# A change to a kernel

A Trainium2 kernel in raw Bass. Each change is traced through the code before it is run; then its result is given, and at the end why.

## The inputs

From the reference program:

~~~python
kernel_name = 'mk_prb_d1_jaxref_r8_0e9f28'
_drawn_inputs = setup_inputs
def setup_inputs(seed: int=0):
    np.random.seed(seed)
    _w = jnp.asarray
    def _L0_attn_setup():
        import jax, jax.numpy as jnp
        import numpy as np
        N_EMBD = 128
        N_HEAD = 16
        HEAD_DIM = N_EMBD // N_HEAD
        LATENT_DIM = N_EMBD // 2
        B, T = (4, 256)
        key = jax.random.key(seed)
        ks = jax.random.split(key, 5)
        def init(k, fan_in, fan_out):
            bound = 1.0 / np.sqrt(fan_in)
            return jax.random.uniform(k, (fan_in, fan_out), jnp.float32, -bound, bound)
        return {'x': jax.random.normal(ks[0], (B, T, N_EMBD), jnp.float32), 'Wc_down': init(ks[1], N_EMBD, LATENT_DIM), 'Wq_up': init(ks[2], LATENT_DIM, N_EMBD), 'Wkv_up': init(ks[3], LATENT_DIM, 2 * HEAD_DIM), 'Wc_proj': init(ks[4], N_EMBD, N_EMBD)}
    _L0_attn_in = _L0_attn_setup()
    def _L0_ffn_setup():
        import jax, jax.numpy as jnp
        import numpy as np
        B, S, D = (2, 256, 128)
        E, K, DFF = (8, 2, 4 * 128)
        EPS_GATE = 1e-08
        EPS_LN = 1e-05
        key = jax.random.key(seed)
        ks = jax.random.split(key, 4)
        scaled = lambda k, shape, fan: jax.random.normal(k, shape, jnp.float32) / np.sqrt(fan).astype(np.float32)
        return {'x': jax.random.normal(ks[0], (B, S, D), jnp.float32), 'Wg': scaled(ks[1], (D, E), D), 'bg': jnp.zeros((E,), jnp.float32), 'W1': scaled(ks[2], (E, D, DFF), D), 'b1': jnp.zeros((E, DFF), jnp.float32), 'W2': scaled(ks[3], (E, DFF, D), DFF), 'b2': jnp.zeros((E, D), jnp.float32), 'gamma': jnp.ones((D,), jnp.float32), 'beta': jnp.zeros((D,), jnp.float32)}
    _L0_ffn_in = _L0_ffn_setup()
    _d = {'L0_attn_x': _L0_attn_in['x'], 'L0_attn_Wc_down': _L0_attn_in['Wc_down'], 'L0_attn_Wq_up': _L0_attn_in['Wq_up'], 'L0_attn_Wkv_up': _L0_attn_in['Wkv_up'], 'L0_attn_Wc_proj': _L0_attn_in['Wc_proj'], 'L0_ffn_Wg': _L0_ffn_in['Wg'], 'L0_ffn_bg': _L0_ffn_in['bg'], 'L0_ffn_W1': _L0_ffn_in['W1'], 'L0_ffn_b1': _L0_ffn_in['b1'], 'L0_ffn_W2': _L0_ffn_in['W2'], 'L0_ffn_b2': _L0_ffn_in['b2'], 'L0_ffn_gamma': _L0_ffn_in['gamma'], 'L0_ffn_beta': _L0_ffn_in['beta']}
    _x0 = _d['L0_attn_x']
    _d['L0_attn_x'] = jax.random.normal(jax.random.fold_in(jax.random.key(seed), 1), (16, 512, 128), dtype=_x0.dtype)
    del _x0
    return _d
def setup_inputs(seed=0):
    import zlib
    import numpy as np
    out = dict(_drawn_inputs(seed))
    spreads = {'L0_ffn_bg': (0.0, 0.435),
     'L0_ffn_b1': (0.0, 0.8),
     'L0_ffn_b2': (0.0, 0.605),
     'L0_ffn_gamma': (1.0, 0.6),
     'L0_ffn_beta': (0.0, 0.8)}
    factors = {'L0_attn_Wc_down': 3.915,
     'L0_attn_Wq_up': 8.0,
     'L0_attn_Wkv_up': 3.992,
     'L0_attn_Wc_proj': 3.981}
    for name, (base, spread) in spreads.items():
        noise = np.random.default_rng([zlib.crc32(name.encode()), seed]).standard_normal(out[name].shape)
        drawn = base * np.exp(spread * noise) if base else spread * noise
        out[name] = jnp.asarray(drawn.astype(out[name].dtype))
    for name, factor in factors.items():
        out[name] = (out[name] * factor).astype(out[name].dtype)
    return out
~~~

## The kernel

This version passes the check below. Parts that the changes do not touch are left out, as marked.

~~~python
from contextlib import ExitStack
import concourse.bass as bass
from concourse import mybir
F32 = mybir.dt.float32
F32R = mybir.dt.float32r
BF16 = mybir.dt.bfloat16
ALU = mybir.AluOpType
ACT = mybir.ActivationFunctionType
AX_X = mybir.AxisListType.X
P = 128
D = 128
NB = 16
T = 512
TT = T // P
NT = NB * TT
H = 16
DH = D // H
LAT = 64
G = 4
NJ = H // G
NSTEP = NB * NJ
E = 8
F = 512
FC = F // P
NC = E * FC
SCALE = 1.0 / float(DH) ** 0.5
EPS_LN = 1e-5
EPS_GATE = 1e-8
C_ID = 0
C_CAUSAL = C_ID + P
C_CAUSALT = C_CAUSAL + P
C_NEGQ = C_CAUSALT + P
C_NEGK = C_NEGQ + 1
C_ONEK = C_NEGK + 1
C_HALF = C_ONEK + 1
C_MONE = C_HALF + TT
C_LESS = C_MONE + NT
C_END = C_LESS + E * E
R_MAX = 3 * DH
MX_UNITS = ((0, 0, 4), (1, 0, 2), (1, 2, 2)) + tuple((i, g, 1) for i in (2, 3) for g in range(G))
EX_UNITS = tuple((i, g, 1) for i in (0, 1) for g in range(G)) + ((2, 0, 2), (2, 2, 2), (3, 0, 4))
NU = len(MX_UNITS)
assert len(EX_UNITS) == NU
RING = 3
EX_DONE = tuple(1 + max(w for w in range(NU) if EX_UNITS[w][0] == i) for i in range(TT))
def bank_freed(w):
    before = [v - NU for v in range(NU) if v % RING == w % RING] + [v for v in range(w) if v % RING == w % RING]
    return before[-1] + 1
ROW_DMAS = 16 * 2 * TT
LW2 = 2
def build(nc, x, wcd, wqu, wkvu, wcp, wg, bg, w1, b1, w2, b2, gamma, beta, const, selc, resid, out):
    with ExitStack() as ctx:
        def sb(name, shape, dt=F32, scope=ctx):
            return scope.enter_context(nc.sbuf_tensor(name, shape, dt))
        def sem(name):
            return ctx.enter_context(nc.semaphore(name))
# ... lines 57 to 77 left out
        A = lambda name, shape, dt=F32: sb(name, shape, dt, scope_a)
# ... lines 79 to 93 left out
        xn = A("xn", [P, 2, T])
        xh = A("xh", [P, 2, T], F32R)
        xl = A("xl", [P, 2, T], F32R)
# ... lines 97 to 100 left out
        rank = A("rank", [P, NT, E])
        kpad = A("kpad", [P, 2, G, T], F32R)
        kh = A("kh", [P, T], F32R)
        kvs = A("kvs", [P, T])
        vv = A("vv", [P, 2, TT, 32])
        qs = A("qs", [P, 4, T], F32R)
        qh = A("qh", [P, 2, T], F32R)
# ... lines 108 to 114 left out
        nmh_r = A("nmh_r", [P, G * TT], F32R)
        ms = A("ms", [2 * G * TT, 2, P], F32R)
        wraw = A("wraw", [P, 2, F])
        cmp = A("cmp", [P, 2, T])
        scope_a.close()
        scope_b = ExitStack()
        B = lambda name, shape, dt=F32: sb(name, shape, dt, scope_b)
        zh = B("zh", [P, 2, T], F32R)
        zl = B("zl", [P, 2, T], F32R)
        selcw = B("selcw", [P, E * P])
# ... lines 125 to 140 left out
        ps = ctx.enter_context(nc.psum_tensor("ps", [P, 8, T], F32))
        PS_MX, PS_EX, PS_PV, PS_MISC = 0, RING, 2 * RING, 2 * RING + 1
        misc = ps[:, PS_MISC, :]
# ... lines 144 to 149 left out
        names = ("const_b", "wcdT_ps", "wcdT", "fold_ps", "fold", "wst0", "wst", "wsth", "wstl", "wgh", "wgl", "kz",
                 "kone", "vz", "vone", "b1_ps", "b1T", "b2h", "b2l",
                 "stat", "mv", "veps", "rstd", "xn", "xT_ps", "xT", "xh0", "xl0", "lg_ps", "lgT", "lt_ps", "lt",
                 "rt", "rexp", "rp", "cw", "wh", "wl",
                 "xh", "xl", "kv_ps", "kh", "kvs", "kpad", "v_ps", "v", "q_ps", "qh", "qs", "mx_ps", "mx", "nm1",
                 "nm", "mT_ps", "mT", "ex_ps", "ex", "pv", "pvs", "pvT_ps", "rden", "y", "yT_ps", "yT",
                 "c_ps", "xo",
                 "cz", "selr", "zh", "zl", "cwst", "ct_ps", "cws", "cb_ps", "cwb", "h_ps", "hf", "hh_a", "hh_d", "hl",
                 "y_ps", "yw", "fadd", "ft_ps", "fst", "fmv", "fve", "frs", "fz", "fg", "fb", "fo", "zero")
        s = {n: sem(f"s_{n}") for n in names}
        s_passed = sem("s_passed")
        s_mrow = [sem(f"s_mrow{i}") for i in range(4)]
        s_out = [sem(f"s_out{i}") for i in range(2)]
        x_v = x.rearrange("b (i p) d -> b p i d", p=P)
        out_v = out.rearrange("b (i p) d -> b p i d", p=P)
        resid_v = resid.rearrange("b (i p) d -> b p i d", p=P)
        def seq_rows(view, b):
            return view[b, :, :, :] if isinstance(b, int) else \
                view[bass.ds(b, 1), :, :, :].rearrange("a p i d -> p (a i) d")
        def stage(it, u, lag, n_all, unroll, per=1):
            assert (u - lag) % per == 0
            n = it * (unroll // per) + (u - lag) // per
            if isinstance(it, int) and not 0 <= n < n_all:
                return None
            return n
        def trips(eng, body, head=1):
            for it in range(head):
                body(it)
            with eng.Fori(head, NB // 2 - 1) as it:
                body(it)
            body(NB // 2 - 1)
        def loops(eng, body, lags, n_steps, unroll, head=1):
            total = -(-(n_steps + max(lags)) // unroll)
            full = n_steps // unroll
            for it in range(head):
                body(it)
            with eng.Fori(head, full) as it:
                body(it)
            for it in range(full, total):
                body(it)
        block = ctx.enter_context(nc.Block())
        LAG0 = dict(x=0, xT=1, lg=2, lt=3)
        LAGA = dict(kv=0, v=1, q=1, mx=2, m=3, ex=4, pv3=5, pvT=5, yT=10, c=11)
        XSLOT = {0: ("kv", 0), 1: ("v", 1), 2: ("yT", 10), 3: ("c", 11)}
        def a_idx(it, u, what):
            per = 4 if what in ("kv", "v", "yT", "c") else 1
            return stage(it, u, LAGA[what], NB if per == 4 else NSTEP, 8, per)
        def a_par(u, what):
            per = 4 if what in ("kv", "v", "yT", "c") else 1
            return (u - LAGA[what]) // per
        def plain(eng):
            eng.sem_inc(s_passed, 1)
        def pair(b, it, u, what):
            return b // 2 if isinstance(b, int) else it + a_par(u, what) // 2
        def misc_freed(it, u, slot):
            order = ("q", "m", "pvT", "x")
            at = u * 4 + order.index(slot)
            while True:
                at -= 1
                pu, ps_ = at // 4, order[at % 4]
                if isinstance(it, int) and 8 * it + pu < 0:
                    return [(s["lt"], NB)]
                what = XSLOT[pu % 4][0] if ps_ == "x" else ps_
                n = a_idx(it, pu, what)
                if n is None:
                    continue
                return {"q": [(s["qs"], n + 1)], "m": [(s["mT"], n + 1)], "pvT": [(s["y"], n + 1)],
                        "kv": [(s["kpad"], n + 1), (s["kvs"], n + 1)], "v": [(s["v"], n + 1)],
                        "yT": [(s["yT"], n + 1)], "c": [(s["xo"], n + 1)]}[what]
        @block.sync
        def _(sp):
# ... lines 221 to 232 left out
            def load_w(k):
                e = k // 2
                if k >= 2:
                    sp.wait_ge(s["wl"], k - 1)
                if k % 2 == 0:
                    sp.dma_start(wraw[:, 0, :], w1[e, :, :]).then_inc(ld["w1"], 16)
                else:
                    sp.dma_start(wraw[:, 1, :].rearrange("p (c d) -> p c d", c=FC),
                                 w2[e, :, :].rearrange("(c p) d -> p c d", p=P)).then_inc(ld["w2"], 16)
            def rows(par):
                return xin[:, par, :].rearrange("p (i d) -> p i d", i=TT)
            for par in range(2):
                sp.dma_start(rows(par), seq_rows(x_v, par)).then_inc(s_x[par], 16)
            with sp.Fori(1, NB // 2) as it:
                for par in range(2):
                    sp.wait_ge(s["xn"], it * 2 + par - 1)
                    sp.dma_start(rows(par), seq_rows(x_v, it * 2 + par)).then_inc(s_x[par], 16)
            sp.wait_ge(s["xn"], NB)
            def body(it):
                for u in range(8):
# ... lines 253 to 260 left out
                                sp.dma_start(qs[R_MAX + r:P:32, r4, bass.ts(i, P)].bitcast(F32),
                                             ms[r * G * TT + i:(r + 1) * G * TT:TT, a_par(u, "m") % 2, :].bitcast(F32))\
                                    .then_inc(s_mrow[r4], 16)
                    if u % 4 == 2:
                        b = a_idx(it, u, "yT")
                        if b is not None:
                            par = a_par(u, "yT") % 2
                            if not (isinstance(b, int) and b < 2):
                                sp.wait_ge(s_xr[par], pair(b, it, u, "yT") * 16)
                            sp.dma_start(rows(par), seq_rows(x_v, b)).then_inc(s_xa[par], 16)
                    if u % 4 == 3:
# ... lines 272 to 282 left out
            def body_b(it):
                for par in range(2):
                    b = it * 2 + par
                    if not (isinstance(b, int) and b < 2):
                        sp.wait_ge(s["fo"], b - 1)
                    sp.dma_start(rows(par), seq_rows(resid_v, b)).then_inc(s_xb[par], 16)
                    if not (isinstance(b, int) and b == 0):
                        store(b - 1, (par + 1) % 2)
            def store(b, par):
                sp.wait_ge(s["fo"], b + 1)
                sp.dma_start(seq_rows(out_v, b), fo[:, par, :].rearrange("p (i d) -> p i d", i=TT))\
                    .then_inc(s_out[par], 16)
# ... lines 295 to 299 left out
        def _(pe):
            def mm3(o, ah, al, bh, bl, start=True, stop=True, skip=False):
                pe.matmul(o, ah, bh, start=start, stop=False, skip_group_check=skip)
                pe.matmul(o, ah, bl, start=False, stop=False, skip_group_check=skip)
                return pe.matmul(o, al, bh, start=False, stop=stop, skip_group_check=skip)
# ... lines 305 to 314 left out
            def body0(it):
                for u in range(2):
# ... lines 317 to 325 left out
                    if b is not None:
                        par = (u - 2) % 2
                        pe.wait_ge(s["xl0"], b + 1)
                        if not (isinstance(it, int) and 2 * it + u == 2):
                            pe.wait_ge(s["lgT"], b)
                        mm3(ps[0:E, 4, :], wgh[:, :], wgl[:, :], xh[:, par, :], xl[:, par, :]).then_inc(s["lg_ps"], 1)
                    b = stage(it, u, LAG0["lt"], NB, 2)
                    if b is not None:
# ... lines 334 to 342 left out
            pe.wait_ge(s["const_b"], 2)
            pe.wait_ge(s["kone"], 1)
            pe.wait_ge(s["vone"], 1)
            pe.wait_ge(s["b1T"], 1)
            def misc_wait(it, u, slot):
                for sm, v in misc_freed(it, u, slot):
                    pe.wait_ge(sm, v)
            def body(it):
                for u in range(8):
                    n_mx, n_ex = a_idx(it, u, "mx"), a_idx(it, u, "ex")
                    first = isinstance(it, int) and it == 0
                    def units(w):
                        masks = []
                        if n_mx is not None:
                            i, g0, gn = MX_UNITS[w]
                            cols = (i + 1) * P
                            r4, kb = a_par(u, "mx") % 4, (a_par(u, "mx") // 4) % 2
                            if w == 0:
                                pe.wait_ge(s["qs"], n_mx + 1)
                            if not (first and n_mx == 0 and w < RING):
                                pe.wait_ge(s["mx"], n_mx * NU + bank_freed(w))
                            o = ps[:, PS_MX + w % RING, :]
                            for h in range(gn):
                                pe.matmul(o[:, h * cols:(h + 1) * cols], qs[:, r4, bass.ts(i, P)],
                                          kpad[:, kb, g0 + h, 0:cols], start=(h == 0), stop=False,
                                          skip_group_check=True)
                                masks.append((o[:, h * cols + i * P:(h + 1) * cols], causal_b, h == gn - 1, "mx_ps"))
                        if n_ex is not None:
                            i, g0, gn = EX_UNITS[w]
                            cols = T - i * P
                            r4, kb = a_par(u, "ex") % 4, (a_par(u, "ex") // 4) % 2
                            if w == 0:
                                pe.wait_ge(s_mrow[r4], (n_ex // 4 + 1) * ROW_DMAS if isinstance(n_ex, int) else
                                           (it * 2 + a_par(u, "ex") // 4 + 1) * ROW_DMAS)
                            if not (first and n_ex == 0 and w < RING):
                                pe.wait_ge(s["ex"], n_ex * NU + bank_freed(w))
                            o = ps[:, PS_EX + w % RING, :]
                            for h in range(gn):
                                pe.matmul(o[:, h * cols:(h + 1) * cols], kpad[:, kb, g0 + h, bass.ts(i, P)],
                                          qs[:, r4, i * P:T], start=(h == 0), stop=False, skip_group_check=True)
                                masks.append((o[:, h * cols:h * cols + P], causal_t, h == gn - 1, "ex_ps"))
                        for o, mask, last, done in masks:
                            mm = pe.matmul(o, ident_b[:, :], mask[:, :], start=False, stop=last,
                                           skip_group_check=True)
                            if last:
                                mm.then_inc(s[done], 1)
                    def pv(i, what="ex"):
                        n = a_idx(it, u, what)
                        if n is None:
                            return
                        vb = (a_par(u, what) // 4) % 2
                        if i == 0 and not (isinstance(n, int) and n == 0):
                            pe.wait_ge(s["pvs"], n)
                        pe.wait_ge(s["ex"], n * NU + EX_DONE[i])
                        for g in range(G):
                            mm = pe.matmul(ps[32 * g:32 * g + 32, PS_PV, i * P:T], vv[:, vb, i, :],
                                           pp[:, i % 2, g, 0:T - i * P], start=(i == 0), stop=(i == TT - 1))
                        mm.then_inc(s["pv"], 1)
                    def q_proj():
                        n = a_idx(it, u, "q")
                        if n is None:
                            return
                        misc_wait(it, u, "q")
                        j, kb = a_par(u, "q") % 4, (a_par(u, "q") // 4) % 2
                        mm3(misc, wsth[:, j, :], wstl[:, j, :], xh[:, kb, :], xl[:, kb, :]).then_inc(s["q_ps"], 1)
                    def max_rows():
                        n = a_idx(it, u, "m")
                        if n is None:
                            return
                        misc_wait(it, u, "m")
                        pe.wait_ge(s["nm"], n + 1)
                        pe.transpose(misc[0:2 * G * TT, 0:P], nmhl[:, a_par(u, "m") % 2, :], ident)\
                            .then_inc(s["mT_ps"], 1)
                    def pv_turn():
                        n = a_idx(it, u, "pvT")
                        if n is None:
                            return
                        misc_wait(it, u, "pvT")
                        pe.wait_ge(s["pvs"], n + 1)
                        for i in range(TT):
                            t = pe.transpose(misc[:, bass.ts(i, P)], pvs[:, bass.ts(i, P)], ident)
                        t.then_inc(s["pvT_ps"], 1)
                    def extra():
                        what, _ = XSLOT[u % 4]
                        n = a_idx(it, u, what)
                        if n is None:
                            return
                        misc_wait(it, u, "x")
                        par = a_par(u, what) % 2
                        if what == "kv":
                            pe.wait_ge(s["xl"], n + 1)
                            mm3(misc, wsth[:, NJ, :], wstl[:, NJ, :], xh[:, par, :], xl[:, par, :])\
                                .then_inc(s["kv_ps"], 1)
                        elif what == "v":
                            pe.wait_ge(s["kvs"], n + 1)
                            for i in range(TT):
                                t = pe.transpose(misc[:, bass.ts(i, P)], kvs[:, bass.ts(i, P)], ident)
                            t.then_inc(s["v_ps"], 1)
                        elif what == "yT":
                            for i in range(TT):
                                t = pe.transpose(misc[:, bass.ts(i, P)], y[:, par, i, :], ident)
                            t.then_inc(s["yT_ps"], 1)
                        else:
                            pe.wait_ge(s["yT"], n + 1)
                            for i in range(TT):
                                t = pe.matmul(misc[:, bass.ts(i, P)], yT[:, bass.ts(i, P)], wcp_s[:, :],
                                              start=True, stop=True)
                            t.then_inc(s["c_ps"], 1)
                    units(0)
                    units(1)
                    pv(3, "pv3")
                    q_proj()
                    units(2)
                    units(3)
                    max_rows()
                    units(4)
                    units(5)
                    pv(0)
                    pv_turn()
                    units(6)
                    units(7)
                    extra()
                    units(8)
                    pv(1)
                    units(9)
                    units(10)
                    pv(2)
            loops(pe, body, LAGA.values(), NSTEP, 8)
# ... lines 471 to 473 left out
            def turn_out(b):
                pe.wait_ge(s["fadd"], (b + 1) * (E - 1))
                if not (isinstance(b, int) and b == 0):
                    pe.wait_ge(s["fz"], b)
                for i in range(TT):
                    o = misc[:, bass.ts(i, P)]
                    pe.matmul(o, cws[0:2 * E, bass.ts(i, P)], b2h[:, :], start=True, stop=False)
                    pe.matmul(o, cws[0:2 * E, bass.ts(i, P)], b2l[:, :], start=False, stop=False)
                    t = pe.matmul(o, facc[:, bass.ts(i, P)], ident, start=False, stop=True)
                t.then_inc(s["ft_ps"], 1)
# ... lines 484 to 524 left out
        def _(act):
            def copy(o, i):
                return act.activation(o, i, ACT.Copy)
# ... lines 528 to 565 left out
            def body(it):
                for u in range(8):
                    n_ex = a_idx(it, u, "ex")
                    if u % 4 == 0:
                        b = a_idx(it, u, "kv")
                        if b is not None:
                            if not (isinstance(b, int) and b < 2):
                                act.wait_ge(s["q_ps"], 4 * b - 4)
                            else:
                                act.wait_ge(s["lg_ps"], NB)
                            act.wait_ge(s["xT"], NB)
                            copy(xh[:, a_par(u, "kv") % 2, :], xT[:, bass.ts(b, T)]).then_inc(s["xh"], 1)
                    def exp_unit(w):
                        if n_ex is None:
                            return
                        i, g0, gn = EX_UNITS[w]
                        cols = T - i * P
                        act.wait_ge(s["ex_ps"], n_ex * NU + w + 1)
                        if g0 == 0 and not (isinstance(n_ex, int) and n_ex == 0 and i < 2):
                            act.wait_ge(s["pv"], n_ex * TT + i - 1)
                        act.activation(pp[:, i % 2, g0:g0 + gn, 0:cols],
                                       ps[:, PS_EX + w % RING, 0:gn * cols].rearrange("p (g c) -> p g c", g=gn),
                                       ACT.Exp, scale=SCALE).then_inc(s["ex"], 1)
                    exp_unit(0)
                    exp_unit(1)
                    n = a_idx(it, u, "pvT")
                    if n is not None:
                        act.wait_ge(s["pv"], (n + 1) * TT)
                        if not (isinstance(n, int) and n == 0):
                            act.wait_ge(s["pvT_ps"], n)
                        copy(pvs[:, :], ps[:, PS_PV, :]).then_inc(s["pvs"], 1)
                    n = a_idx(it, u, "q")
                    if n is not None:
                        act.wait_ge(s["q_ps"], n + 1)
                        if not (isinstance(n, int) and n < 2):
                            act.wait_ge(s["qs"], n - 1)
                        copy(qh[:, a_par(u, "q") % 2, :], misc).then_inc(s["qh"], 1)
                    exp_unit(2)
                    exp_unit(3)
                    n = a_idx(it, u, "m")
                    if n is not None:
                        act.wait_ge(s["mT_ps"], n + 1)
                        if not (isinstance(n, int) and n < 2):
                            r4 = (a_par(u, "m") - 2) % 4
                            act.wait_ge(s_mrow[r4], ((n - 2) // 4 + 1) * ROW_DMAS if isinstance(n, int) else
                                        (it * 2 + (a_par(u, "m") - 2) // 4 + 1) * ROW_DMAS)
                        copy(ms[:, a_par(u, "m") % 2, :], misc[0:2 * G * TT, 0:P]).then_inc(s["mT"], 1)
                    for w in range(4, 8):
                        exp_unit(w)
                    what, _ = XSLOT[u % 4]
                    n = a_idx(it, u, what)
                    if n is not None:
                        par = a_par(u, what) % 2
                        if what == "kv":
                            act.wait_ge(s["kv_ps"], n + 1)
                            if not (isinstance(n, int) and n == 0):
                                act.wait_ge(s["kpad"], n)
                                act.wait_ge(s["v_ps"], n)
                            copy(kh[:, :], misc).then_inc(s["kh"], 1)
                            copy(kvs[:, :], misc).then_inc(s["kvs"], 1)
                        elif what == "v":
                            act.wait_ge(s["v_ps"], n + 1)
                            if not (isinstance(n, int) and n < 2):
                                act.wait_ge(s["pv"], (4 * n - 4) * TT)
                            copy(vv[:, par, :, 0:DH], misc.rearrange("p (i c) -> p i c", i=TT)
                                 [:, :, R_MAX:R_MAX + DH]).then_inc(s["v"], 1)
                        elif what == "yT":
                            act.wait_ge(s["yT_ps"], n + 1)
                            if not (isinstance(n, int) and n == 0):
                                act.wait_ge(s["c_ps"], n)
                            copy(yT[:, :], misc).then_inc(s["yT"], 1)
                    for w in range(8, NU):
                        exp_unit(w)
            loops(act, body, LAGA.values(), NSTEP, 8, head=2)
            act.wait_ge(s["xo"], NB)
            act.wait_ge(ld["sel"], 16)
            copy(selr[:, :], selcw[:, :]).then_inc(s["selr"], 1)
            def split_x(b, par, first):
                if not first:
                    act.wait_ge(s["h_ps"], (b - 1) * NC)
                copy(zh[:, par, :], xT[:, bass.ts(b, T)]).then_inc(s["zh"], 1)
            split_x(0, 0, True)
            def body_b(it):
                for par in range(2):
                    b = it * 2 + par
                    first = isinstance(b, int) and b == 0
                    if first:
                        act.wait_ge(s["cw"], 1)
                    else:
                        act.wait_ge(s["ct_ps"], b)
                    copy(cwst[:, :], cwhl[:, bass.ts(b, TT), :].bitcast(F32).rearrange("p i r -> p (i r)"))\
                        .then_inc(s["cwst"], 1)
                    for c in range(NC):
# ... lines 659 to 663 left out
                        if c % 2:
                            act.wait_ge(s["hf"], b * NC + c + 1)
                            if not (first and c < 4):
                                act.wait_ge(s["y_ps"], b * NC + c - 3)
                            copy(hh[:, c % 4, :], hf[:, c % 4, :]).then_inc(s["hh_a"], 1)
                        if c == 2:
                            act.wait_ge(s["ct_ps"], b + 1)
# ... lines 671 to 687 left out
        def _(dve):
# ... lines 689 to 760 left out
            def body(it):
                for u in range(8):
                    n_mx = a_idx(it, u, "mx")
                    if u % 4 == 0:
                        b = a_idx(it, u, "kv")
                        if b is not None:
                            dve.wait_ge(s["xh"], b + 1)
                            par = a_par(u, "kv") % 2
                            dve.tensor_tensor(xl[:, par, :], xT[:, bass.ts(b, T)], xh[:, par, :].bitcast(F32),
                                              ALU.subtract).then_inc(s["xl"], 1)
                    def reduce(w):
                        if n_mx is None:
                            return
                        i, g0, gn = MX_UNITS[w]
                        cols = (i + 1) * P
                        dve.wait_ge(s["mx_ps"], n_mx * NU + w + 1)
                        if w == 0 and not (isinstance(n_mx, int) and n_mx == 0):
                            dve.wait_ge(s["nm"], n_mx)
                        dve.tensor_reduce(nm[:, :].rearrange("p (g i) -> p g i", g=G)[:, g0:g0 + gn, i],
                                          ps[:, PS_MX + w % RING, 0:gn * cols].rearrange("p (g c) -> p g c", g=gn),
                                          AX_X, ALU.max, negate=True).then_inc(s["mx"], 1)
                    for w in range(3):
                        reduce(w)
                    n = a_idx(it, u, "q")
                    if n is not None:
                        par = a_par(u, "q")
                        dve.wait_ge(s["qh"], n + 1)
                        if not (isinstance(n, int) and n < 4):
                            dve.wait_ge(s["ex_ps"], (n - 3) * NU)
                        dve.scalar_tensor_tensor(out=qs[:, par % 4, :], in0=qh[:, par % 2, :].bitcast(F32), scalar=negq,
                                                 in1=misc, op0=ALU.mult, op1=ALU.add).then_inc(s["qs"], 1)
                    for w in range(3, 7):
                        reduce(w)
                    n = a_idx(it, u, "pvT")
                    if n is not None:
# ... lines 796 to 801 left out
                        if par % 4 == 0 and not (isinstance(n, int) and n < 8):
                            dve.wait_ge(s["yT_ps"], (n if isinstance(n, int) else 0) // 4 - 1 if isinstance(n, int)
                                        else it * 2 + par // 4 - 1)
                        j = par % 4
                        dve.tensor_tensor(
                            y[:, (par // 4) % 2, :, j * G * DH:(j + 1) * G * DH].rearrange("p i (g c) -> p i g c", g=G),
                            misc.rearrange("p (i g c) -> p i g c", i=TT, g=G)[:, :, :, 0:DH],
                            rden[:, :].rearrange("p (i g a) -> p i g a", i=TT, a=1).to_broadcast([P, TT, G, DH]),
                            ALU.mult).then_inc(s["y"], 1)
                    reduce(7)
                    what, _ = XSLOT[u % 4]
                    n = a_idx(it, u, what)
                    if n is not None and what == "kv":
                        dve.wait_ge(s["kh"], n + 1)
                        dve.wait_ge(s["kvs"], n + 1)
                        par = a_par(u, what) % 2
                        if not (isinstance(n, int) and n < 2):
                            dve.wait_ge(s["ex_ps"], (4 * n - 4) * NU)
                        else:
                            dve.wait_ge(s["kone"], 1)
                        for g in range(G):
                            r = slice(32 * g, 32 * g + R_MAX)
                            t = dve.scalar_tensor_tensor(out=kpad[r, par, g, :], in0=kh[r, :].bitcast(F32),
                                                         scalar=negk[r, :], in1=misc[r, :], op0=ALU.mult, op1=ALU.add)
                        t.then_inc(s["kpad"], 1)
                    if n is not None and what == "c":
                        dve.wait_ge(s["c_ps"], n + 1)
                        par = a_par(u, what) % 2
                        dve.wait_ge(s_xa[par], (pair(n, it, u, what) + 1) * 16)
                        xb = xin[:, par, :]
                        dve.tensor_tensor(xb, xb, misc, ALU.add).then_inc(s["xo"], 1)
                    for w in range(8, NU):
                        reduce(w)
                    if n_mx is not None:
                        par = a_par(u, "mx") % 2
                        dve.wait_ge(s["mx"], (n_mx + 1) * NU)
                        dve.tensor_copy(nmh_r[:, :], nm[:, :]).then_inc(s["nm1"], 1)
                        dve.wait_ge(s["nm1"], n_mx + 1)
                        if not (isinstance(n_mx, int) and n_mx < 2):
                            dve.wait_ge(s["mT_ps"], n_mx - 1)
                        dve.tensor_copy(nmhl[:, par, 0:G * TT], nmh_r[:, :].bitcast(F32))
                        dve.tensor_tensor(nmhl[:, par, G * TT:], nm[:, :], nmh_r[:, :].bitcast(F32), ALU.subtract)\
                            .then_inc(s["nm"], 1)
            loops(dve, body, LAGA.values(), NSTEP, 8, head=2)
            dve.wait_ge(s["c_ps"], NB)
            dve.wait_ge(s["xo"], NB)
            dve.memset(selcw[:, :], 0.0).then_inc(s["cz"], 1)
            dve.memset(cws[:, :].bitcast(F32), 0.0).then_inc(s["cz"], 1)
            def split_x(b, par):
                dve.wait_ge(s["zh"], b + 1)
                dve.tensor_tensor(zl[:, par, :], xT[:, bass.ts(b, T)], zh[:, par, :].bitcast(F32), ALU.subtract)\
                    .then_inc(s["zl"], 1)
            split_x(0, 0)
            def weigh(b, e, first):
                dve.wait_ge(s["y_ps"], b * NC + (e + 1) * FC)
                dve.wait_ge(s["cwb"], b * E + e + 1)
                if e == 0:
                    if not first:
                        dve.wait_ge(s["ft_ps"], b)
                    o = facc[:, :]
                else:
                    if not (first and e < 3):
                        dve.wait_ge(s["fadd"], b * (E - 1) + max(e - 2, 0))
                    o = yw[:, e % 2, :]
                dve.tensor_tensor(o, ps[:, 4 + e % 2, :], cwb[:, e % 2, :], ALU.mult).then_inc(s["yw"], 1)
            def out_stats(b):
                dve.wait_ge(s["ft_ps"], b + 1)
                if not (isinstance(b, int) and b == 0):
                    dve.wait_ge(s["fz"], b)
                for i in range(TT):
                    t = dve.bn_stats(fst[:, i, :], misc[:, bass.ts(i, D)])
                t.then_inc(s["fst"], 1)
                dve.wait_ge(s["fst"], b + 1)
                plain(dve)
                for i in range(TT):
                    t = dve.bn_aggr(fmv[:, i, :], fst[:, i, :])
                t.then_inc(s["fmv"], 1)
            def out_norm(b):
                dve.wait_ge(s["frs"], b + 1)
                dve.wait_ge(s["fmv"], b + 1)
                if not (isinstance(b, int) and b == 0):
                    dve.wait_ge(s["fo"], b)
                for i in range(TT):
                    t = dve.tensor_scalar(fz[:, bass.ts(i, D)], misc[:, bass.ts(i, D)], fmv[:, i, 0:1],
                                          frs[:, i:i + 1], ALU.subtract, ALU.mult)
                t.then_inc(s["fz"], 1)
# ... lines 888 to 915 left out
        def _(pool):
# ... lines 917 to 921 left out
            def body0(it):
                for u in range(2):
                    b = stage(it, u, LAG0["x"], NB, 2)
                    if b is None:
                        continue
                    pool.wait_ge(s["mv"], b + 1)
                    if not (isinstance(it, int) and it == 0):
                        pool.wait_ge(s["xn"], b - 1)
                    plain(pool)
                    pool.tensor_scalar(veps[:, u, :], mv[:, u, :, 1], EPS_LN, None, ALU.add).then_inc(s["veps"], 1)
                    pool.wait_ge(s["veps"], b + 1)
                    pool.tensor_tensor(rstd[:, u, :], veps[:, u, :], half, ALU.pow).then_inc(s["rstd"], 1)
# ... lines 934 to 936 left out
            def router():
                count = [0]
                def then(ins):
                    count[0] += 1
                    ins.then_inc(s["rp"], 1)
                    pool.wait_ge(s["rp"], count[0])
                def sum8(o, a, n):
                    then(pool.tensor_tensor(a[:, 0:n, 0:4], a[:, 0:n, 0:4], a[:, 0:n, 4:8], ALU.add))
                    then(pool.tensor_tensor(a[:, 0:n, 0:2], a[:, 0:n, 0:2], a[:, 0:n, 2:4], ALU.add))
                    then(pool.tensor_tensor(o, a[:, 0:n, 0], a[:, 0:n, 1], ALU.add))
# ... lines 947 to 951 left out
                NG = T // (E * E)
# ... lines 953 to 978 left out
            def split_w(k):
                e, raw = k // 2, wraw[:, k % 2, :]
                hi, lo = ((w1h, w1l), (w2h, w2l))[k % 2]
                pool.wait_ge(ld["w1"] if k % 2 == 0 else ld["w2"], 16 * (e + 1))
                pool.tensor_copy(hi[:, bass.ts(e, F)], raw).then_inc(s["wh"], 1)
                pool.wait_ge(s["wh"], k + 1)
                pool.tensor_tensor(lo[:, bass.ts(e, F)], raw, hi[:, bass.ts(e, F)].bitcast(F32), ALU.subtract)\
                    .then_inc(s["wl"], 1)
# ... lines 987 to 1012 left out
            def body_b(it):
                for par in range(2):
                    b = it * 2 + par
                    first = isinstance(b, int) and b == 0
                    if not first:
                        finish(b - 1, (par + 1) % 2, (it - 1 + par) * 16)
                    for e in range(1, E):
                        pool.wait_ge(s["yw"], b * E + e + 1)
                        if not (first and e == 1):
                            pool.wait_ge(s["fadd"], b * (E - 1) + e - 1)
                        pool.tensor_tensor(facc[:, :], facc[:, :], yw[:, e % 2, :], ALU.add).then_inc(s["fadd"], 1)
            trips(pool, body_b, 2)
            finish(NB - 1, 1, (NB // 2 - 1) * 16)
_INS = ["L0_attn_x", "L0_attn_Wc_down", "L0_attn_Wq_up", "L0_attn_Wkv_up", "L0_attn_Wc_proj", "L0_ffn_Wg",
        "L0_ffn_bg", "L0_ffn_W1", "L0_ffn_b1", "L0_ffn_W2", "L0_ffn_b2", "L0_ffn_gamma", "L0_ffn_beta"]
def kernel(**inputs):
# ... lines 1029 to 1050 left out
    for name, a in [(n, inputs[n]) for n in _INS] + [("const", const), ("selc", selc)]:
        a = _np.ascontiguousarray(a)
        arrays[f"in_{name}_dram"] = a
        args.append(nc.dram_tensor(f"in_{name}_dram", a.shape, _mybir.dt.from_np(a.dtype), kind="ExternalInput").ap())
    out = nc.dram_tensor("out_0_dram", (NB, T, D), _mybir.dt.float32, kind="ExternalOutput").ap()
    resid = nc.dram_tensor("resid", (NB, T, D), _mybir.dt.float32, kind="Internal").ap()
# ... lines 1057 to 1060 left out
~~~

## The check

Each version is built for the chip and then run in the instruction-level simulator with its race detector on. The run must end, and the outputs must be finite and agree with the reference within bounds. A version can fail by a data race, a semaphore race, a deadlock, NaN or inf, wrong values, a read of memory that it has not written, or a refusal by the build. The simulator fills memory that was never written with NaN and refuses most reads of bytes that still belong to an earlier tile.

## Change 1, to the kernel above

~~~diff
--- before.py
+++ after.py
@@ -46,6 +46,7 @@
 def bank_freed(w):
     before = [v - NU for v in range(NU) if v % RING == w % RING] + [v for v in range(w) if v % RING == w % RING]
     return before[-1] + 1
+KEY_DMAS = 16 * G
 ROW_DMAS = 16 * 2 * TT
 LW2 = 2
 def build(nc, x, wcd, wqu, wkvu, wcp, wg, bg, w1, b1, w2, b2, gamma, beta, const, selc, resid, out):
@@ -101,6 +102,7 @@
         rank = A("rank", [P, NT, E])
         kpad = A("kpad", [P, 2, G, T], F32R)
         kh = A("kh", [P, T], F32R)
+        kf = A("kf", [P, T], F32R)
         kvs = A("kvs", [P, T])
         vv = A("vv", [P, 2, TT, 32])
         qs = A("qs", [P, 4, T], F32R)
@@ -115,7 +117,7 @@
         nmh_r = A("nmh_r", [P, G * TT], F32R)
         ms = A("ms", [2 * G * TT, 2, P], F32R)
         wraw = A("wraw", [P, 2, F])
-        cmp = A("cmp", [P, 2, T])
+        cmp = xn
         scope_a.close()
         scope_b = ExitStack()
         B = lambda name, shape, dt=F32: sb(name, shape, dt, scope_b)
@@ -151,13 +153,14 @@
                  "kone", "vz", "vone", "b1_ps", "b1T", "b2h", "b2l",
                  "stat", "mv", "veps", "rstd", "xn", "xT_ps", "xT", "xh0", "xl0", "lg_ps", "lgT", "lt_ps", "lt",
                  "rt", "rexp", "rp", "cw", "wh", "wl",
-                 "xh", "xl", "kv_ps", "kh", "kvs", "kpad", "v_ps", "v", "q_ps", "qh", "qs", "mx_ps", "mx", "nm1",
+                 "xh", "xl", "kv_ps", "kh", "kvs", "kf", "v_ps", "v", "q_ps", "qh", "qs", "mx_ps", "mx", "nm1",
                  "nm", "mT_ps", "mT", "ex_ps", "ex", "pv", "pvs", "pvT_ps", "rden", "y", "yT_ps", "yT",
                  "c_ps", "xo",
                  "cz", "selr", "zh", "zl", "cwst", "ct_ps", "cws", "cb_ps", "cwb", "h_ps", "hf", "hh_a", "hh_d", "hl",
                  "y_ps", "yw", "fadd", "ft_ps", "fst", "fmv", "fve", "frs", "fz", "fg", "fb", "fo", "zero")
         s = {n: sem(f"s_{n}") for n in names}
         s_passed = sem("s_passed")
+        s_kpad = [sem(f"s_kpad{i}") for i in range(2)]
         s_mrow = [sem(f"s_mrow{i}") for i in range(4)]
         s_out = [sem(f"s_out{i}") for i in range(2)]
         x_v = x.rearrange("b (i p) d -> b p i d", p=P)
@@ -200,9 +203,11 @@
         def plain(eng):
             eng.sem_inc(s_passed, 1)
         def pair(b, it, u, what):
+            if what == "mx4":
+                return b // 2 if isinstance(b, int) else it + a_par(u, "mx") // 8
             return b // 2 if isinstance(b, int) else it + a_par(u, what) // 2
         def misc_freed(it, u, slot):
-            order = ("q", "m", "pvT", "x")
+            order = ("m", "q", "pvT", "x")
             at = u * 4 + order.index(slot)
             while True:
                 at -= 1
@@ -214,7 +219,7 @@
                 if n is None:
                     continue
                 return {"q": [(s["qs"], n + 1)], "m": [(s["mT"], n + 1)], "pvT": [(s["y"], n + 1)],
-                        "kv": [(s["kpad"], n + 1), (s["kvs"], n + 1)], "v": [(s["v"], n + 1)],
+                        "kv": [(s["kf"], n + 1), (s["kvs"], n + 1)], "v": [(s["v"], n + 1)],
                         "yT": [(s["yT"], n + 1)], "c": [(s["xo"], n + 1)]}[what]
         @block.sync
         def _(sp):
@@ -261,6 +266,17 @@
                                 sp.dma_start(qs[R_MAX + r:P:32, r4, bass.ts(i, P)].bitcast(F32),
                                              ms[r * G * TT + i:(r + 1) * G * TT:TT, a_par(u, "m") % 2, :].bitcast(F32))\
                                     .then_inc(s_mrow[r4], 16)
+                    if u % 4 == 0:
+                        b = a_idx(it, u, "kv")
+                        if b is not None:
+                            par = a_par(u, "kv") % 2
+                            sp.wait_ge(s["kf"], b + 1)
+                            if not (isinstance(b, int) and b < 2):
+                                sp.wait_ge(s["ex_ps"], (4 * b - 4) * NU)
+                            for g in range(G):
+                                r = slice(32 * g, 32 * g + R_MAX)
+                                sp.dma_start(kpad[r, par, g, :].bitcast(F32), kf[r, :].bitcast(F32))\
+                                    .then_inc(s_kpad[par], 16)
                     if u % 4 == 2:
                         b = a_idx(it, u, "yT")
                         if b is not None:
@@ -359,6 +375,9 @@
                             r4, kb = a_par(u, "mx") % 4, (a_par(u, "mx") // 4) % 2
                             if w == 0:
                                 pe.wait_ge(s["qs"], n_mx + 1)
+                                if a_par(u, "mx") % 4 == 0:
+                                    b = n_mx // 4 if isinstance(n_mx, int) else it * 2 + a_par(u, "mx") // 4
+                                    pe.wait_ge(s_kpad[kb], (pair(b, it, u, "mx4") + 1) * KEY_DMAS)
                             if not (first and n_mx == 0 and w < RING):
                                 pe.wait_ge(s["mx"], n_mx * NU + bank_freed(w))
                             o = ps[:, PS_MX + w % RING, :]
@@ -449,21 +468,21 @@
                                               start=True, stop=True)
                             t.then_inc(s["c_ps"], 1)
                     units(0)
+                    pv(3, "pv3")
                     units(1)
-                    pv(3, "pv3")
-                    q_proj()
+                    max_rows()
                     units(2)
                     units(3)
-                    max_rows()
+                    q_proj()
                     units(4)
                     units(5)
                     pv(0)
+                    units(6)
                     pv_turn()
-                    units(6)
                     units(7)
-                    extra()
                     units(8)
                     pv(1)
+                    extra()
                     units(9)
                     units(10)
                     pv(2)
@@ -587,21 +606,13 @@
                                        ps[:, PS_EX + w % RING, 0:gn * cols].rearrange("p (g c) -> p g c", g=gn),
                                        ACT.Exp, scale=SCALE).then_inc(s["ex"], 1)
                     exp_unit(0)
-                    exp_unit(1)
                     n = a_idx(it, u, "pvT")
                     if n is not None:
                         act.wait_ge(s["pv"], (n + 1) * TT)
                         if not (isinstance(n, int) and n == 0):
                             act.wait_ge(s["pvT_ps"], n)
                         copy(pvs[:, :], ps[:, PS_PV, :]).then_inc(s["pvs"], 1)
-                    n = a_idx(it, u, "q")
-                    if n is not None:
-                        act.wait_ge(s["q_ps"], n + 1)
-                        if not (isinstance(n, int) and n < 2):
-                            act.wait_ge(s["qs"], n - 1)
-                        copy(qh[:, a_par(u, "q") % 2, :], misc).then_inc(s["qh"], 1)
-                    exp_unit(2)
-                    exp_unit(3)
+                    exp_unit(1)
                     n = a_idx(it, u, "m")
                     if n is not None:
                         act.wait_ge(s["mT_ps"], n + 1)
@@ -610,7 +621,15 @@
                             act.wait_ge(s_mrow[r4], ((n - 2) // 4 + 1) * ROW_DMAS if isinstance(n, int) else
                                         (it * 2 + (a_par(u, "m") - 2) // 4 + 1) * ROW_DMAS)
                         copy(ms[:, a_par(u, "m") % 2, :], misc[0:2 * G * TT, 0:P]).then_inc(s["mT"], 1)
-                    for w in range(4, 8):
+                    exp_unit(2)
+                    exp_unit(3)
+                    n = a_idx(it, u, "q")
+                    if n is not None:
+                        act.wait_ge(s["q_ps"], n + 1)
+                        if not (isinstance(n, int) and n < 2):
+                            act.wait_ge(s["qs"], n - 1)
+                        copy(qh[:, a_par(u, "q") % 2, :], misc).then_inc(s["qh"], 1)
+                    for w in range(4, 9):
                         exp_unit(w)
                     what, _ = XSLOT[u % 4]
                     n = a_idx(it, u, what)
@@ -619,7 +638,7 @@
                         if what == "kv":
                             act.wait_ge(s["kv_ps"], n + 1)
                             if not (isinstance(n, int) and n == 0):
-                                act.wait_ge(s["kpad"], n)
+                                act.wait_ge(s["kf"], n)
                                 act.wait_ge(s["v_ps"], n)
                             copy(kh[:, :], misc).then_inc(s["kh"], 1)
                             copy(kvs[:, :], misc).then_inc(s["kvs"], 1)
@@ -634,7 +653,7 @@
                             if not (isinstance(n, int) and n == 0):
                                 act.wait_ge(s["c_ps"], n)
                             copy(yT[:, :], misc).then_inc(s["yT"], 1)
-                    for w in range(8, NU):
+                    for w in range(9, NU):
                         exp_unit(w)
             loops(act, body, LAGA.values(), NSTEP, 8, head=2)
             act.wait_ge(s["xo"], NB)
@@ -779,7 +798,7 @@
                         dve.tensor_reduce(nm[:, :].rearrange("p (g i) -> p g i", g=G)[:, g0:g0 + gn, i],
                                           ps[:, PS_MX + w % RING, 0:gn * cols].rearrange("p (g c) -> p g c", g=gn),
                                           AX_X, ALU.max, negate=True).then_inc(s["mx"], 1)
-                    for w in range(3):
+                    for w in range(4):
                         reduce(w)
                     n = a_idx(it, u, "q")
                     if n is not None:
@@ -789,7 +808,7 @@
                             dve.wait_ge(s["ex_ps"], (n - 3) * NU)
                         dve.scalar_tensor_tensor(out=qs[:, par % 4, :], in0=qh[:, par % 2, :].bitcast(F32), scalar=negq,
                                                  in1=misc, op0=ALU.mult, op1=ALU.add).then_inc(s["qs"], 1)
-                    for w in range(3, 7):
+                    for w in range(4, 7):
                         reduce(w)
                     n = a_idx(it, u, "pvT")
                     if n is not None:
@@ -809,28 +828,24 @@
                             rden[:, :].rearrange("p (i g a) -> p i g a", i=TT, a=1).to_broadcast([P, TT, G, DH]),
                             ALU.mult).then_inc(s["y"], 1)
                     reduce(7)
+                    reduce(8)
                     what, _ = XSLOT[u % 4]
                     n = a_idx(it, u, what)
                     if n is not None and what == "kv":
                         dve.wait_ge(s["kh"], n + 1)
                         dve.wait_ge(s["kvs"], n + 1)
-                        par = a_par(u, what) % 2
-                        if not (isinstance(n, int) and n < 2):
-                            dve.wait_ge(s["ex_ps"], (4 * n - 4) * NU)
-                        else:
-                            dve.wait_ge(s["kone"], 1)
-                        for g in range(G):
-                            r = slice(32 * g, 32 * g + R_MAX)
-                            t = dve.scalar_tensor_tensor(out=kpad[r, par, g, :], in0=kh[r, :].bitcast(F32),
-                                                         scalar=negk[r, :], in1=misc[r, :], op0=ALU.mult, op1=ALU.add)
-                        t.then_inc(s["kpad"], 1)
+                        if not (isinstance(n, int) and n == 0):
+                            dve.wait_ge(s_kpad[(a_par(u, what) - 1) % 2], (n - 1) // 2 * KEY_DMAS + KEY_DMAS
+                                        if isinstance(n, int) else (it + (a_par(u, what) - 1) // 2 + 1) * KEY_DMAS)
+                        dve.scalar_tensor_tensor(out=kf[:, :], in0=kh[:, :].bitcast(F32), scalar=negk, in1=misc,
+                                                 op0=ALU.mult, op1=ALU.add).then_inc(s["kf"], 1)
                     if n is not None and what == "c":
                         dve.wait_ge(s["c_ps"], n + 1)
                         par = a_par(u, what) % 2
                         dve.wait_ge(s_xa[par], (pair(n, it, u, what) + 1) * 16)
                         xb = xin[:, par, :]
                         dve.tensor_tensor(xb, xb, misc, ALU.add).then_inc(s["xo"], 1)
-                    for w in range(8, NU):
+                    for w in range(9, NU):
                         reduce(w)
                     if n_mx is not None:
                         par = a_par(u, "mx") % 2
~~~

### Trace

1. Hunks in order.
- `KEY_DMAS = 16 * G` = 64, a new constant.
- New SBUF buffer `kf` [P, T] F32R in scope A. `cmp` becomes another name for `xn` (both [P, 2, T] F32).
- Semaphore `kpad` is replaced by `kf`; `s_kpad[0..1]` is added.
- `pair` gains a case "mx4". `misc_freed` takes the order m, q, pvT, x; "kv" is freed by `kf` and `kvs`.
- SP: four DMAs from `kf` to `kpad` per block.
- PE: a wait on `s_kpad` before the first `mx` unit of a block; pv3, max_rows, q_proj, pv_turn and extra move.
- ACT: pvs, m and q copies move; E8 goes before the extra copy; the `kh` guard becomes `kf`.
- DVE: R3 precedes `qs`, R8 precedes the extra; four `kpad` writes become one `kf` write with a wait on `s_kpad`.

2. Space. `cmp` gives back 4 KiB per partition and `kf` takes 2 KiB, so scope A shrinks.

3. Operands of the new write. `dve.scalar_tensor_tensor(out=kf[:, :], in0=kh..., scalar=negk, in1=misc` has one PSUM input, one SBUF input and a [P,1] scalar, all starting at partition 0. `copy(kh[:, :], misc)` writes all 128 partitions first, and the old form used the same rows `32g..32g+23` of the same operands. The DMA keeps source and destination partitions equal and bitcasts both sides to F32, so the rounded bits travel unchanged. DMA touches only SBUF here, which is allowed.

4. Do the `kpad` DMAs follow its constant fill? The removed DVE block held `dve.wait_ge(s["kone"], 1)`. PE has `pe.wait_ge(s["kone"], 1)` before `body`; then comes `kv_ps`, ACT's `kh`, DVE's `kf`, SP's `sp.wait_ge(s["kf"], b + 1)`. The chain replaces the lost wait.

5. Does a `kpad` DMA overwrite keys that PE still reads? For b = 2, SP waits `ex_ps` at (8-4)*11 = 44, meaning steps 0..3 are finished, all of block 0; `mx` of those steps is earlier on PE. The Trainium skill's TensorE page says MATMULs complete in program order, so the increment on the last mask covers them. For b = 15 the value is 56*11, steps 0..55, which includes block 13 (52..55). Closed.

6. Does PE read `kpad` before it lands? `mx` of block b begins at u = 4b+2. Integer case b = 0: `(0 + 1) * 64` on `s_kpad[0]`. b = 1 (u = 6): pair 0, 64 on `s_kpad[1]`. Register trip it = 3: u = 2 is b = 6, value (3+0+1)*64 = 256, four blocks 0, 2, 4, 6. u = 6 has a_par 4, and 4//8 = 0, also 256 for b = 7. Last trip it = 7: 512, eight blocks. For u = 0, 1 a_par is -2, -1, whose remainders 2, 3 skip the wait. `ex` comes later on the same queue.

7. Can other increments meet that wait? The Trainium skill's DMA page warns that only the full count proves the data landed when DMAs share a semaphore. The value covers all four DMAs, so that holds unless block b+2 adds early. Its DMAs need `ex_ps` of every step of block b, which PE issues after the wait. DVE's wait for block n-1 precedes `kf` n, which precedes `kf` n+1 and its DMAs. Neither wait can be met early.

8. Reuse of `kf`. For n = 1 DVE waits `s_kpad[0]` at 64; n = 2 waits `s_kpad[1]` at 64. Register: u = 0 gives a_par 0, index (-1)%2 = 1, value (it-1+1)*64 = it*64; at it = 1 that is 64, block 1. u = 4 gives index 0, (it+1)*64; at it = 1 128, blocks 0 and 2. Correct. `kh` is rewritten only after `s["kf"] >= n`.

9. `misc` turn order. PE now issues max_rows, q_proj, pv_turn, extra, matching `("m", "q", "pvT", "x")`. At u = 1, m is absent, so q waits `kf` 1 and `kvs` 1; at u = 5, m waits `kf` 2 and q waits `mT` 3. Question: at it = 1, u = 0, the predecessor of m is x at u = -1, "c" with n = 2*1-3 = -1, so the wait is `xo >= 0`, which holds nothing back. The real predecessor is pvT at absolute 7, read by DVE until `y` 3. PE passes `units(1)` first, which waits `mx` for R10 of the previous turn, and max_rows waits `nm`; both follow `y` in DVE's queue. The missing wait is covered. In the tail u = 70, yT for block 15 walks back past empty slots to pvT at 68, `y >= 64`; closed.

10. Deadlock over a turn. PE: U0, pv3, U1, m, U2, U3, q, U4, U5, pv0, U6, pvT, U7, U8, pv1, x, U9, U10, pv2. ACT: E0, pvs, E1, m, E2, E3, q, E4..E8, x, E9, E10. DVE: R0..R3, qs, R4..R6, y, R7, R8, x, R9, R10, nm. Unit w ≥ 3 needs R(w-3) and E(w-3).
pvs needs pv3, which needs only the previous turn's E10. U3 needs R0, E0. q needs ACT's m, which needs PE's m and, from n = 2 on, SP's row DMAs of step n-2. qs needs `qh`, after E3, and U3 is already issued. U6 needs R3, E3; pvT needs qs; y needs pvT. U7 needs R4, E4; U8 needs R5, E5; pv1 needs E7. E8 needs pv0, reached before U6. x on PE needs y; ACT's x follows E8, DVE's follows R8, and U8 precedes x on PE. U9 and U10 need R6, E6 and R7, E7; E10 needs pv1. No cycle.

11. SP's place in it. At u = 4b SP handles the rows of m (u) before waiting `kf` (u), and m precedes x on PE. `ex` at 4b+1 needs rows issued at 4b before that wait. The next rows at 4b+1 feed `ex` at 4b+2. `kf` b never waits for a later SP item: it needs only DMAs of block b-1. No cycle.

12. `pv` and `pp`. pv0 of step n waits `pvs >= n`, met by the pvs copy after pv3 in the same turn, so the PV bank is drained before restart. E8 waits `pv >= 4n+1`, the read of `pp[:, 0]` by pv0, so moving it ahead of the extra keeps the guard.

13. `cmp = xn`. The router lines are partly left out. Its input logits come through `lt`, which follows `lg_ps`, `xT` and the transposes that read `xn`, so phase-0 readers are done for any block whose `lt` is in. Question: could scope B writes hit `cmp` at its new address while the router runs? `zh` waits `xo` NB and `ld["sel"]`; whether those order it after the router rests on unseen SP and pool lines, so this stays a small doubt. `rank` sits in the same scope.

14. Forecast. No printed line leaves an access open. The riskiest new access is the DMA into `kpad` against PE's reads, closed by `sp.wait_ge(s["ex_ps"], (4 * b - 4) * NU)` and `pe.wait_ge(s_kpad[kb], ...)`. The remaining doubt is the alias of `cmp`, as a data race. The version is expected to pass.

Verdict before the run: it passes the check (chance of passing: 80 in 100).

### Result

The version failed with a data race.

~~~text
RaceCondition: Single-core race (core 0)
WRITE(selcw) without proper synchronization with prior op READ(xn) which is Pool instruction #143, but this WRITE is only synchronized with Pool instructions through #67.
Prior Instruction I-10711 :  PL TensorTensor wait:S[s_rp]>=71 out=[dt.float32@xn_set:[[1024, 128], [8, 64], [1, 4]]] in=[dt.float32@xn_set:[[1024, 128], [8, 64], [1, 4]], dt.float32@xn_set+4:[[1024, 128], [8, 64], [1, 4]]] op=AluOpType.add  update:S[s_rp]++1
Current Instruction I-8985 : DVE Memset wait:S[s_xo]>=16 out=[dt.float32@selcw_set:[[1024, 128], [1, 1024]]] mode=Const constant=0  update:S[s_cz]++1
~~~

## Trying a fix

Step 13 left this open for `zh`; the message shows it at `selcw`. Its memset waits `xo` at 16, ordering Pool only through #67, while the router's #143 reads `xn` through `cmp = xn`. DVE must await `cw`, which likely ends the router; this also orders the later `cws` memset.

~~~diff
--- before.py
+++ after.py
@@ -861,4 +861,5 @@
             dve.wait_ge(s["c_ps"], NB)
             dve.wait_ge(s["xo"], NB)
+            dve.wait_ge(s["cw"], 1)
             dve.memset(selcw[:, :], 0.0).then_inc(s["cz"], 1)
             dve.memset(cws[:, :].bitcast(F32), 0.0).then_inc(s["cz"], 1)
~~~

ACT already takes `cw` at 1 as the sign that `cwhl` is ready for every block, so the router's reads of `cmp` should precede it. The DVE wait then orders both memsets after them, with the alias kept and no space added. The router likely needs nothing from DVE after phase 0, so no cycle is expected. What remains is the unseen place of the `cw` increment and of any other early write into scope B. Chance of passing: 84 in 100.

The patched version passed the check.

The run confirms that waiting for `cw` orders the `selcw` memset after the router's reads of `xn`; the patched version was not run on a chip. This cures the fault and keeps the alias. DVE gives up starting scope B's work while the router still runs. That `cw` ends the router was a guess at left-out lines, backed by ACT's printed wait. The `cws` memset gains the same order, and no run tested whether it needs it.

## Why change 1 failed

Scope A is closed before scope B is laid over the same addresses, so a name moved to an earlier buffer of scope A also moves under other scope B buffers. Before the change `cmp` had its own place at the end of scope A, likely not under `selcw`, and the memset had the same two waits. The rule is the Trainium skill's: engines run in parallel and only semaphores order them. A chip could lose router values to the zeros if Pool ran late.

The trace in hindsight. Step 13 reached the right place and stopped short. It asked whether scope B writes could hit `cmp` while the router runs, but tested only `zh`, and left the matter to "unseen SP and pool lines". The printed DVE line `dve.memset(selcw[:, :], 0.0)` was not visited. Its waits are `c_ps` and `xo`, both from the attention phase, and neither is fed by the router in any printed line. The first printed wait for the router is ACT's `act.wait_ge(s["cw"], 1)` in `body_b`, which is later work.

Step 2 counted the alias as space returned and did not ask which scope B buffers cover the new address. Printed sizes put `selcw` 8 to 12 KiB into scope B, after `zh` and `zl`; the start of `xn` is not printed, so the overlap was a suspicion to rank high, not a proof. Step 14's "No printed line leaves an access open" was false for the same memset.

To carry over. When a scratch buffer is aliased to one elsewhere in a scope that a later scope overlays, list the first writers, on each engine, of the later scope's buffers that may cover the new address, and check that each is ordered after the last user of the scratch.
